# A change to a kernel

A Trainium2 kernel in Tile for eight cores. Each change is traced through the code before it is run; then its result is given, and at the end why.

## The inputs

From the reference program:

~~~python
kernel_name = 'mk_macaron_d1_jaxref_r4_16e6c2'
_drawn_inputs = setup_float32
def setup_float32(seed: int=0):
    np.random.seed(seed)
    _w = jnp.asarray
    def _L0_attn_setup():
        import jax, jax.numpy as jnp
        import numpy as np
        B, T, C = (4, 1024, 256)
        H = 16
        LS = 64
        EPS = 1e-06
        def rmsnorm(x, w):
            xf = x.astype(jnp.float32)
            y = xf * jax.lax.rsqrt(jnp.mean(xf * xf, axis=-1, keepdims=True) + EPS)
            return y.astype(x.dtype) * w
        key = jax.random.key(0)
        k1, k2, k3 = jax.random.split(key, 3)
        x = jax.random.normal(k1, (B, T, C), dtype=jnp.float32)
        w_qkv = jax.random.normal(k2, (C, 3 * C), dtype=jnp.float32) * (1.0 / np.sqrt(C))
        ln_w = jnp.ones((C,), dtype=jnp.float32)
        w_proj = jax.random.normal(k3, (C, C), dtype=jnp.float32) * (1.0 / np.sqrt(C))
        return {'x': x, 'w_qkv': w_qkv, 'ln_w': ln_w, 'w_proj': w_proj}
    _L0_attn_in = _L0_attn_setup()
    def _L0_ffn_setup():
        import jax, jax.numpy as jnp
        import numpy as np
        B, S, H = (4, 512, 256)
        E, K = (8, 2)
        I_R, I_S = (4 * H, 8 * H)
        CAP_FACTOR = 1.25
        SCALE = 1.0
        key = jax.random.key(0)
        ks = jax.random.split(key, 9)
        std = 0.02
        return {'x': jax.random.normal(ks[0], (B, S, H), jnp.float32), 'router_w': std * jax.random.normal(ks[1], (E, H), jnp.float32), 'rg': std * jax.random.normal(ks[2], (E, H, I_R), jnp.float32), 'ru': std * jax.random.normal(ks[3], (E, H, I_R), jnp.float32), 'rd': std * jax.random.normal(ks[4], (E, I_R, H), jnp.float32), 'sg': std * jax.random.normal(ks[5], (H, I_S), jnp.float32), 'su': std * jax.random.normal(ks[6], (H, I_S), jnp.float32), 'sd': std * jax.random.normal(ks[7], (I_S, H), jnp.float32)}
    _L0_ffn_in = _L0_ffn_setup()
    _d = {'L0_attn_x': _L0_attn_in['x'], 'L0_attn_w_qkv': _L0_attn_in['w_qkv'], 'L0_attn_ln_w': _L0_attn_in['ln_w'], 'L0_attn_w_proj': _L0_attn_in['w_proj'], 'L0_ffn_router_w': _L0_ffn_in['router_w'], 'L0_ffn_rg': _L0_ffn_in['rg'], 'L0_ffn_ru': _L0_ffn_in['ru'], 'L0_ffn_rd': _L0_ffn_in['rd'], 'L0_ffn_sg': _L0_ffn_in['sg'], 'L0_ffn_su': _L0_ffn_in['su'], 'L0_ffn_sd': _L0_ffn_in['sd']}
    _x0 = _d['L0_attn_x']
    _d['L0_attn_x'] = jax.random.normal(jax.random.fold_in(jax.random.key(0), 1), (2, 2048, 256), dtype=_x0.dtype)
    del _x0
    return _d
def setup_float32(seed=0):
    import zlib
    import numpy as np
    out = dict(_drawn_inputs(seed))
    spreads = {'L0_attn_ln_w': (1.0, 0.2)}
    factors = {'L0_ffn_router_w': 3.758, 'L0_ffn_rg': 3.293, 'L0_ffn_ru': 3.254, 'L0_ffn_rd': 3.248}
    for name, (base, spread) in spreads.items():
        noise = np.random.default_rng([zlib.crc32(name.encode()), seed]).standard_normal(out[name].shape)
        drawn = base * np.exp(spread * noise) if base else spread * noise
        out[name] = jnp.asarray(drawn.astype(out[name].dtype))
    for name, factor in factors.items():
        out[name] = (out[name] * factor).astype(out[name].dtype)
    return out
def setup_inputs():
    return {k: jnp.asarray(v).astype(jnp.bfloat16) for k, v in setup_float32(0).items()}
~~~

## The kernel

This version passes the check below. Parts that the changes do not touch are left out, as marked.

~~~python
from contextlib import nullcontext
import numpy as np
import ml_dtypes
import concourse.bass as bass
from concourse import mybir
from concourse.replica_groups import get_cc_xor_peer_info
F32 = mybir.dt.float32
BF = mybir.dt.bfloat16
FH = mybir.dt.float16
I32 = mybir.dt.int32
U32 = mybir.dt.uint32
ALU = mybir.AluOpType
ACTF = mybir.ActivationFunctionType
AX = mybir.AxisListType.X
GROUPS = [list(range(8))]
CORE = ("core_a", "core_b", "hbm")
EPS_LN = 1e-5
EPS_ATT = 1e-6
EPS_MOE = float(np.finfo(np.float32).eps)
NEG = -1e30
def input_shard_spec():
    return {
        "L0_attn_x": ("core_a", ("core_b", "hbm"), None),
        "L0_ffn_rg": (CORE, None, None),
        "L0_ffn_ru": (CORE, None, None),
        "L0_ffn_rd": (CORE, None, None),
    }
def _constants():
# ... lines 29 to 37 left out
    before = np.zeros((128, 15, 4, 8), np.float32)
# ... lines 39 to 47 left out
    causal = np.tile(causal1, (1, 8))
# ... lines 49 to 57 left out
    ca = np.concatenate([causal, basel.reshape(128, 1024), np.tile(caust, (1, 4))], axis=1).astype(
# ... lines 59 to 67 left out
    ebase = np.tile(640.0 * e8, 4)
# ... lines 69 to 80 left out
def kernel(tc, ins, outs):
# ... lines 82 to 95 left out
    ):
        with tc.high_priority():
            pid = nc.gpsimd.partition_id()
        xb = pp.tile([128, 4, 256], BF, name="xb")
# ... lines 100 to 102 left out
        cb = cp.tile([128, cb_np.shape[1]], BF, name="cb")
        nc.scalar.dma_start(out=cb[:], in_=cb_d[:, :])
        scr = cp.tile([128, 1], F32, name="scr")
        zeros = cp.tile([128, 512], BF, name="zeros")
        nc.vector.memset(zeros[:], 0.0)
        table = nc.scalar.activation(scr[:], zeros[:, 0:1], ACTF.Silu)
        cf = cp.tile([128, cf_np.shape[1]], F32, name="cf")
        ch = cp.tile([128, ch_np.shape[1]], FH, name="ch")
        lnw = cp.tile([128, 2], BF, name="lnw")
# ... lines 112 to 130 left out
        rw = cp.tile([8, 256], BF, name="rw")
        nc.sync.dma_start(out=rw[:], in_=ins["L0_ffn_router_w"][:, :])
        w_sg = wp.tile([128, 2, 2048], BF, name="w_sg")
        w_su = wp.tile([128, 2, 2048], BF, name="w_su")
        w_sd = wp.tile([128, 16, 256], BF, name="w_sd")
        w_rg = wp.tile([128, 2, 1024], BF, name="w_rg")
        w_ru = wp.tile([128, 2, 1024], BF, name="w_ru")
        w_rd = wp.tile([128, 8, 256], BF, name="w_rd")
        w_qkv = wp.tile([128, 2, 768], BF, name="w_qkv")
        w_pr = wp.tile([128, 2, 256], BF, name="w_pr")
        ca = cp.tile([128, ca_np.shape[1]], BF, name="ca")
# ... lines 142 to 150 left out
        def hold(w, src):
            nc.gpsimd.tensor_copy(w[(slice(0, 1), 0, slice(0, 1))], src)
        def load_routed(src):
            for w, n in ((w_rg, "rg"), (w_ru, "ru"), (w_rd, "rd")):
                hold(w, src)
                nc.sync.dma_start(out=w[:], in_=ins["L0_ffn_" + n][0].rearrange("(k p) i -> p k i", p=128))
        def load_rest(src):
            hold(w_sd, src)
            nc.sync.dma_start(out=w_sd[:], in_=ins["L0_ffn_sd"].rearrange("(k p) i -> p k i", p=128))
            hold(w_qkv, src)
            nc.sync.dma_start(out=w_qkv[:], in_=ins["L0_attn_w_qkv"].rearrange("(k p) i -> p k i", p=128))
            hold(w_pr, src)
            nc.sync.dma_start(out=w_pr[:], in_=ins["L0_attn_w_proj"].rearrange("(k p) i -> p k i", p=128))
            nc.gpsimd.tensor_copy(ca[0:1, 0:1], src)
            nc.sync.dma_start(out=ca[:], in_=ca_d[:, :])
        def warm(n):
            wps = ps.tile([128, 512], F32, name="wps", tag="gu", bufs=6)
            for _ in range(n):
                nc.tensor.matmul(wps[:], zeros[:, 0:128], zeros[:], start=True, stop=True)
        rwT = cp.tile([128, 2, 8], BF, name="rwT")
        rsum = cp.tile([128, 8], F32, name="rsum")
        osel = cp.tile([32, 4], BF, name="osel")
        before = cp.tile([32, 8, 32], BF, name="before")
        def router_setup():
            tp = ps.tile([128, 2, 8], BF, name="tp", tag="tp")
            for k in range(2):
                nc.tensor.transpose(tp[:, k, :], rw[:, k * 128 : (k + 1) * 128], ident[0:8, 0:8])
            nc.vector.tensor_copy(rwT[:], tp[:])
        def router_sums():
            rsp = ps.tile([128, 8], F32, name="rsp", tag="tp")
            for k in range(2):
                nc.tensor.matmul(rsp[:], ones, rwT[:, k, :], start=k == 0, stop=k == 1)
            nc.vector.tensor_copy(rsum[:], rsp[:])
        def core_setup():
            with tc.issue_after(pows[-1].ins):
                nc.gpsimd.tensor_copy(osel[:], oselc[:, bass.ds(pid * 4, 4)])
                nc.gpsimd.tensor_copy(
                    before[:].rearrange("p c x -> p (c x)"), beforec[:, bass.ds((7 - pid) * 32, 256)]
                )
        iotaw = cp.tile([128, 128, 8], FH, name="iotaw")
        hmask = cp.tile([128, 2, 8, 64], FH, name="hmask")
        lnq = cp.tile([128, 2], F32, name="lnq")
        vbd = pp.tile([128, 4, 2, 8, 2, 17], FH, name="vbd")
        every = pp.tile([128, 4, 8, 256], BF, name="every")
        def list_setup():
            nc.vector.tensor_copy(iotaw[:], iota0.unsqueeze(2).broadcast_to((128, 128, 8)))
        def late_setup():
            with tc.issue_after(pows[-1].ins):
                nc.gpsimd.memset(vbd[:], 0.0)
                nc.gpsimd.memset(vbd[0:64, :, :, :, 0, 16:17], 1.0)
                nc.gpsimd.memset(vbd[64:128, :, :, :, 1, 16:17], 1.0)
            nc.vector.tensor_tensor(lnq[:], lnw[:], lnw[:], ALU.mult)
            nc.vector.tensor_scalar(lnq[:], lnq[:], 0.25, None, ALU.mult)
            for k in range(2):
                nc.vector.tensor_scalar(
                    hmask[:, k].rearrange("p h c -> p (h c)"), hmaskc, lnq[:, k : k + 1], None, ALU.mult
                )
# ... lines 208 to 214 left out
        def powm(out_ap, in_ap, n):
            with tc.high_priority():
                pows.append(nc.gpsimd.tensor_tensor(out_ap, in_ap, mhalf[:, 0:n], ALU.pow))
        def ln_stats(xt, mv, tiles):
            for t in tiles:
                st = wk.tile([128, 6], F32, name="st", tag="st", bufs=4)
                nc.vector.bn_stats(st[:], xt[:, t, :])
                nc.vector.bn_aggr(mv[:, t, :], st[:])
        def ln_rstd(mv, rstd, t0, n):
            ve = wk.tile([128, n], F32, name="ve", tag="ve%d" % n, bufs=4)
            nc.vector.tensor_scalar(ve[:], mv[:, t0 : t0 + n, 1], EPS_LN, None, ALU.add)
            powm(rstd[:, t0 : t0 + n], ve[:], n)
        def ln_apply(xt, xln, mv, rstd, t, eng):
            return eng.tensor_scalar(
                xln, xt[:, t, :], mv[:, t, 0:1], rstd[:, t : t + 1], ALU.subtract, ALU.mult
            )
        def transposed(xln, xlnT, t):
            tp = ps.tile([128, 2, 128], FH, name="tp", tag="tp")
            for k in range(2):
                nc.tensor.transpose(tp[:, k, :], xln[:, t, k * 128 : (k + 1) * 128], identh)
            nc.scalar.copy(xlnT[:, :, t * 128 : (t + 1) * 128], tp[:])
        def glu(w_g, w_u, k_it, rhsT, n, hT):
            for it in range(k_it):
                s = slice(it * 128, (it + 1) * 128)
                gu = ps.tile([128, 2, 256], F32, name="gu", tag="gu", bufs=6)
                for w, o in ((w_g, gu[:, 0, :n]), (w_u, gu[:, 1, :n])):
                    for k in range(2):
                        nc.tensor.matmul(o, w[:, k, s], rhsT[:, k, :n], start=k == 0, stop=k == 1)
                a = wk.tile([128, 512], F32, name="a", tag="silu", bufs=5)
                nc.scalar.activation(a[:, :n], gu[:, 0, :n], ACTF.Silu)
                last = nc.vector.tensor_tensor(hT[:, it, :n], gu[:, 1, :n], a[:, :n], ALU.mult)
            return last
        def ffn(layer, xt, xln, xlnT, mv, rstd, xraw=None, front=None):
            L = str(layer)
            rows = nc.dram_tensor("rows" + L, (128, 8, 1024), FH)
            eo = nc.dram_tensor("eo" + L, (8, 128, 1280), BF)
            b48 = (128, 4, 8)
            b248 = (128, 2, 4, 8)
            lg = wk.tile([128, 4, 8], F32, name="lg")
            mx = pp.tile([128, 4, 8], F32, name="mx", tag="mx")
            is01 = pp.tile([128, 2, 4, 8], F32, name="is01", tag="is01")
            selT = pp.tile([32, 128], BF, name="selT", tag="selT")
            selA = pp.tile([32, 8, 128], BF, name="selA", tag="selA")
            hS = pp.tile([128, 16, 512], BF, name="hS", tag="hS")
            xg = pp.tile([128, 5, 256], FH, name="xg", tag="xg")
            idx = wk.tile([128, 2, 4], I32, name="idx")
            wv = wk.tile([128, 2, 4], F32, name="wv")
            d = {}
            def router_logits():
                lp = ps.tile([128, 4, 8], F32, name="lp", tag="tp")
                for t in range(4):
                    ts = slice(t * 128, (t + 1) * 128)
                    for k in range(2):
                        src = xlnT if xraw is None else xraw
                        nc.tensor.matmul(lp[:, t, :], src[:, k, ts], rwT[:, k, :], start=k == 0, stop=k == 1)
                d["lp"] = lp
            def router_offset():
                mw = wk.tile([128, 4, 8], F32, name="mw")
                nc.vector.tensor_tensor(
                    mw[:], mv[:, :, 0:1].broadcast_to(b48), rsum[:].unsqueeze(1).broadcast_to(b48), ALU.mult
                )
                d["mw"] = mw
            def router_top2():
# ... lines 278 to 281 left out
                mi = wk.tile([128, 4, 8], U32, name="mi")
# ... lines 283 to 292 left out
                sel = wk.tile([128, 4, 8], BF, name="sel")
                d["sel"] = sel
                nc.vector.tensor_tensor(sel[:], is01[:, 0], is01[:, 1], ALU.add)
            def selection_transposed():
                sel = d["sel"]
                sT = ps.tile([32, 128], F32, name="sT", tag="tp")
                nc.tensor.matmul(sT[:], sel[:].rearrange("p t e -> p (t e)"), ident, start=True, stop=True)
                nc.vector.tensor_copy(selT[:], sT[:])
# ... lines 301 to 317 left out
            def own_column():
                op = ps.tile([128, 8, 4], F32, name="op", tag="tp")
                for c in range(8):
                    nc.tensor.matmul(op[:, c, :], selA[:, c, :], osel[:], start=True, stop=True)
                own = wk.tile([128, 32], BF, name="own")
                nc.vector.tensor_copy(own[:], op[:].rearrange("p c t -> p (c t)"))
                d["own"] = own
            def own_places():
                own = d["own"]
                pp2 = ps.tile([128, 2, 32], F32, name="pp2", tag="tp")
                nc.tensor.matmul(pp2[:, 0, :], ones, own[:], start=True, stop=True)
                nc.tensor.matmul(pp2[:, 1, :], tri2, own[:], start=True, stop=True)
                scn = wk.tile([128, 32], F32, name="scn")
                nc.vector.tensor_tensor_scan(scn[:], scanm, pp2[:, 0, :], 0.0, ALU.mult, ALU.add)
                val = wk.tile([128, 32], I32, name="val")
                nc.vector.scalar_tensor_tensor(val[:], scn[:], 4095.0, pp2[:, 1, :], ALU.add, ALU.add)
                lo_i = wk.tile([128, 32], I32, name="lo_i")
                nc.vector.tensor_scalar(lo_i[:], val[:], 127, None, ALU.bitwise_and)
                hi = wk.tile([128, 32], I32, name="hi")
                nc.vector.tensor_scalar(hi[:], val[:], 7, None, ALU.arith_shift_right)
                lo = wk.tile([128, 32], FH, name="lo")
                nc.vector.tensor_copy(lo[:], lo_i[:])
                hoh = wk.tile([128, 5, 32], FH, name="hoh")
# ... lines 341 to 347 left out
                rh = wk.tile([128, 5, 32], FH, name="rh")
                nc.vector.tensor_tensor(rh[:], hoh[:], rowid.unsqueeze(1).broadcast_to(b532), ALU.mult)
                d["lo"], d["rh"] = lo, rh
                d["lp2"] = ps.tile([128, 5], F32, name="lp2", tag="tp")
            def one_hot(jb):
                oh = wk.tile([128, 128, 8], FH, name="oh", tag="oh", bufs=4)
                nc.vector.tensor_tensor(
                    oh[:],
                    iotaw[:],
                    d["lo"][:, jb * 8 : jb * 8 + 8].unsqueeze(1).broadcast_to((128, 128, 8)),
                    ALU.is_equal,
                )
                d["oh", jb] = oh
            def place(jb):
                for j in range(8 * jb, 8 * jb + 8):
                    nc.tensor.matmul(
                        d["lp2"][:], d["oh", jb][:, :, j % 8], d["rh"][:, :, j], start=j == 0, stop=j == 31
                    )
            def fetch():
                lst = wk.tile([128, 5], I32, name="lst")
# ... lines 368 to 379 left out
            def pe(it, c0=0, n=512, eng=None):
                s = slice(it * 128, (it + 1) * 128)
                if n == 256:
                    gu = ps.tile([128, 2, 256], F32, name="gu", tag="gu", bufs=6)
                    g, u = gu[:, 0, :], gu[:, 1, :]
                else:
                    g = ps.tile([128, 512], F32, name="g", tag="gu", bufs=6)[:]
                    u = ps.tile([128, 512], F32, name="u", tag="gu", bufs=6)[:]
                for w, o in ((w_sg, g), (w_su, u)):
                    for k in range(2):
                        nc.tensor.matmul(o, w[:, k, s], xlnT[:, k, c0 : c0 + n], start=k == 0, stop=k == 1)
                a = wk.tile([128, 512], F32, name="a", tag="silu", bufs=5)
                silus.append(nc.scalar.activation(a[:, :n], g, ACTF.Silu))
                if eng is not None:
                    us = wk.tile([128, 256], F32, name="us", tag="us", bufs=3)
# ... lines 395 to 398 left out
            def mul(it, c0=0, n=512):
                if (it, c0) not in ua:
                    return
                u, a = ua.pop((it, c0))
                nc.vector.scalar_tensor_tensor(hS[:, it, c0 : c0 + n], u, 0.5, a[:, :n], ALU.mult, ALU.mult)
            def token_scale():
                ms = wk.tile([128, 4], F32, name="ms")
                nc.vector.tensor_tensor(ms[:], rstd[:], rstd[:], ALU.mult)
                nc.vector.tensor_tensor(ms[:], ms[:], mv[:, :, 1], ALU.mult)
                nc.vector.tensor_scalar(ms[:], ms[:], EPS_MOE, None, ALU.add)
                r2 = wk.tile([128, 4], F32, name="r2")
                powm(r2[:], ms[:], 4)
                d["r2"] = r2
            def combine_weights():
                r2 = d["r2"]
                if xraw is not None:
                    nc.vector.tensor_tensor(r2[:], r2[:], rstd[:], ALU.mult)
                dd = wk.tile([128, 4], F32, name="dd")
                nc.vector.tensor_tensor(dd[:], mx[:, :, 0], mx[:, :, 1], ALU.subtract)
                nc.vector.tensor_tensor(dd[:], dd[:], r2[:], ALU.mult)
                th = wk.tile([128, 4], F32, name="th")
                nc.scalar.activation(th[:], dd[:], ACTF.Tanh, scale=0.5)
                hw = wk.tile([128, 2, 4], F32, name="hw")
                d["th"], d["hw"] = th, hw
            def carry():
                cap = ps.tile([32, 128], F32, name="cap", tag="tp")
                for c in range(8):
                    nc.tensor.matmul(cap[:], before[:, c, :], selA[:, c, :], start=c == 0, stop=c == 7)
                d["cap"] = cap
            def token_places():
                th, hw = d["th"], d["hw"]
                nc.vector.tensor_scalar(hw[:, 0], th[:], 0.25, 0.25, ALU.mult, ALU.add)
                nc.vector.tensor_scalar(hw[:, 1], th[:], -0.25, 0.25, ALU.mult, ALU.add)
                car = wk.tile([32, 1], F32, name="car")
                nc.vector.tensor_reduce(car[:], d["cap"][:], AX, ALU.add)
                posT = wk.tile([32, 128], F32, name="posT")
                nc.vector.tensor_tensor_scan(posT[:], onesf[0:32, :], selT[:], car[:], ALU.mult, ALU.add)
                posh = wk.tile([32, 128], FH, name="posh")
                nc.vector.tensor_scalar(posh[:], posT[:], -1.0, 1000.0, ALU.add, ALU.min)
                d["posh"] = posh
            def token_index():
                pt2 = ps.tile([128, 32], FH, name="pt2", tag="tp")
                nc.tensor.transpose(pt2[:], d["posh"][:], identh[0:32, 0:32])
                po = wk.tile([128, 32], I32, name="po")
                nc.vector.tensor_copy(po[:], pt2[:])
                hio = wk.tile([128, 32], I32, name="hio")
                nc.vector.tensor_scalar(hio[:], po[:], 7, None, ALU.arith_shift_right)
                va = wk.tile([128, 4, 8], F32, name="va")
                nc.vector.tensor_scalar(va[:].rearrange("p t e -> p (t e)"), po[:], 640.0, None, ALU.is_lt)
                r1 = wk.tile([128, 32], F32, name="r1")
                nc.vector.scalar_tensor_tensor(r1[:], hio[:], -639.0, ebase, ALU.mult, ALU.add)
                va2 = wk.tile([128, 2, 4, 8], F32, name="va2")
                nc.vector.tensor_tensor(va2[:], is01[:], va[:].unsqueeze(1).broadcast_to(b248), ALU.mult)
                ro = wk.tile([128, 4, 8], F32, name="ro")
# ... lines 453 to 455 left out
                vs = wk.tile([128, 2, 4], F32, name="vs")
                nc.vector.tensor_reduce(vs[:], va2[:], AX, ALU.add)
                rr = wk.tile([128, 2, 4, 8], F32, name="rr")
                nc.vector.tensor_tensor(rr[:], va2[:], ro[:].unsqueeze(1).broadcast_to(b248), ALU.mult)
                nc.vector.tensor_tensor(wv[:], d["hw"][:], vs[:], ALU.mult)
                idxf = wk.tile([128, 2, 4], F32, name="idxf")
# ... lines 462 to 466 left out
            def ahead(n, lag=3, eng=None):
                for _ in range(n):
                    pe(*half[done[0]], eng=eng)
                    done[0] += 1
                    behind(lag)
            def behind(lag):
                while done[1] < done[0] - lag:
                    mul(*half[done[1]])
                    done[1] += 1
# ... lines 476 to 561 left out
            def down(t, ks=range(16)):
                if ks[0] == 0:
                    acc[t] = ps.tile([128, 256], F32, name="dp", tag="gu", bufs=6)
# ... lines 565 to 574 left out
            def own_tokens():
                token_places()
                token_index()
                for t in range(4):
                    for i in range(2):
                        nc.gpsimd.tensor_scalar(wdiag[:, t, i, :], identh, wv[:, i, t : t + 1], None, ALU.mult)
            wdiag = pp.tile([128, 4, 2, 128], FH, name="wdiag", tag="wdiag")
            eos = pp.tile([128, 5, 256], BF, name="eos", tag="eos")
# ... lines 583 to 586 left out
            ) as cc:
                for ch_, (i0, ni) in enumerate(chunks):
                    n = ni * 128
                    xgT = wk.tile([128, 2, 256], FH, name="xgT", tag="xgT")
                    tp = ps.tile([128, 2, 256], FH, name="tp", tag="tp")
# ... lines 592 to 599 left out
                    hR = wk.tile([128, 8, 256], BF, name="hR", tag="hR")
                    last = glu(w_rg, w_ru, 8, xgT, n, hR)
                    for i in range(ni):
                        ep = ps.tile([128, 256], F32, name="ep", tag="gu", bufs=6)
# ... lines 604 to 621 left out
            def gather(t, only=None, yg=None):
                if yg is None:
                    yg = wk.tile([128, 2, 256], BF, name="yg", tag="yg", bufs=4)
                for i in range(2) if only is None else (only,):
                    gather_one(yg, i, t)
                return yg
            def gather_one(yg, i, t):
                nc.gpsimd.indirect_dma_start(
                    out=yg[:, i, :],
                    out_offset=None,
                    in_=eo_v,
                    in_offset=bass.IndirectOffsetOnAxis(ap=idx[:, i, t : t + 1], axis=0),
                )
            def combine(t, yg):
                for i in range(2):
                    nc.tensor.matmul(acc[t][:], wdiag[:, t, i, :], yg[:, i, :], start=False, stop=i == 1)
                return acc[t]
            def rest(n):
                ahead(min(n, total - done[0]), 1)
                behind(0)
            yield gather, combine, down, rest
        def tile_steps(t, h, xt, xnew, xlnT2):
# ... lines 644 to 656 left out
            xl = wk.tile([128, 1, 256], FH, name="xl", bufs=4)
            st = wk.tile([128, 6], F32, name="st", tag="st", bufs=4)
            ve = wk.tile([128, 1], F32, name="ve", tag="ve1", bufs=4)
# ... lines 660 to 675 left out
            tp = ps.tile([128, 2, 128], FH, name="tp", tag="tp")
# ... lines 677 to 679 left out
            xT = wk.tile([128, 2, 256], FH, name="xT", bufs=4)
# ... lines 681 to 686 left out
            qk = ps.tile([128, 512], F32, name="qk", tag="gu", bufs=6)
# ... lines 688 to 690 left out
            ssq = wk.tile([128, 2], F32, name="ssq", bufs=4)
            sqj = wk.tile([128, 256], BF, name="sqj", bufs=4)
# ... lines 693 to 697 left out
            rqk = wk.tile([128, 2], F32, name="rqk", bufs=4)
            nc.vector.tensor_scalar(ssq[:], ssq[:], 1.0 / 256, EPS_ATT, ALU.mult, ALU.add)
            yield "rqk", "G", 664, (("ssq",),), None, ()
            powm(rqk[:], ssq[:], 2)
            qn = wk.tile([128, 256], FH, name="qn", bufs=3)
            kn = wk.tile([128, 256], FH, name="kn", bufs=3)
            yield "qn", "D", 392, (("rqk",),), None, ()
            nc.vector.tensor_scalar(qn[:], qk[:, 0:256], rqk[:, 0:1], None, ALU.mult)
            yield "kn", "A", 358, (("qn",),), None, ("qk%d" % t,)
            nc.scalar.activation(kn[:], qk[:, 256:512], ACTF.Copy, scale=rqk[:, 1:2])
            yield "tq", "P", 264, (("kn",), ("qn",)), ("tp", "tq%d" % t), ()
            tq = ps.tile([128, 4, 128], FH, name="tq", tag="tp")
            for i in range(4):
                nc.tensor.transpose(
                    tq[:, i, :], (qn, kn)[i // 2][:, i % 2 * 128 : i % 2 * 128 + 128], identh
                )
            yield "qT", "A", 478, (("tq",),), None, ("tq%d" % t,)
            qkT = wk.tile([128, 4, 128], FH, name="qkT", bufs=4)
            nc.scalar.copy(qkT[:], tq[:])
            kbd = wk.tile([128, 2, 2, 8, 64], FH, name="kbd", bufs=3)
            nm = wk.tile([128, 16], F32, name="nm", bufs=4)
            S, ST = {}, {}
            h.update(kbd=kbd, qkT=qkT, ST=ST)
            for k in range(2):
                yield "kb%d" % k, "D", 602, (("qT",),), None, ()
                shape = (128, 2, 8, 64)
                nc.vector.tensor_tensor(
                    kbd[:, k],
                    qkT[:, 2 + k, :].rearrange("p (g c) -> p g c", g=2).unsqueeze(2).broadcast_to(shape),
                    hmask[:, k].unsqueeze(1).broadcast_to(shape),
                    ALU.mult,
                )
                yield "S%d" % k, "P", 635, (("kb%d" % k,),), ("gu", "S%d%d" % (k, t)), ()
                S[k] = ps.tile([128, 512], F32, name="S", tag="gu", bufs=6)
                nc.tensor.matmul(S[k][:], ident, causal, start=True, stop=False, skip_group_check=True)
                for g in range(2):
                    nc.tensor.matmul(
                        S[k][64 * g : 64 * g + 64, :],
                        qkT[:, k, 64 * g : 64 * g + 64],
                        kbd[:, k, g].rearrange("p h c -> p (h c)"),
                        start=False,
                        stop=True,
                        skip_group_check=True,
                    )
            for k in range(2):
                yield "nm%d" % k, "D", 598, (("S%d" % k,),), None, ("S%d%d" % (k, t),)
                nc.vector.tensor_reduce(
                    nm[:, 8 * k : 8 * k + 8], S[k][:].rearrange("p (h c) -> p h c", c=64), AX, ALU.max, negate=True
                )
            nmb = wk.tile([128, 2, 16], BF, name="nmb", bufs=4)
            yield "nb", "D", 290, (("nm1",), ("nm0",)), None, ()
            nc.vector.tensor_copy(nmb[:, 0, :], nm[:])
            nc.vector.tensor_tensor(nmb[:, 1, :], nm[:], nmb[:, 0, :], ALU.subtract)
            yield "nt", "P", 66, (("nb",),), ("tp", "nt%d" % t), ()
            nt = ps.tile([128, 128], F32, name="nt", tag="tp")
            nc.tensor.matmul(nt[64:96, :], nmb[:].rearrange("p a h -> p (a h)"), ident, start=True, stop=True)
            yield "ca", "A", 158, (("nt",),), None, ("nt%d" % t,)
            nc.scalar.copy(baser[64:96, t, :], nt[64:96, :])
            PT = wk.tile([128, 8, 128], FH, name="PT", bufs=3)
            for k in range(2):
                yield "U%d" % k, "P", 264, (("ca",), ("T%d" % k,)), None, ()
                for a in range(4):
                    nc.tensor.matmul(
                        ST[k][:, a, :], basel[:, 4 * k + a, :], baser[0:96, t, :], start=False, stop=True,
                        skip_group_check=True,
                    )
                yield "e%d" % k, "A", 478, (("U%d" % k,),), None, ("T%d%d" % (k, t),)
                nc.scalar.activation(PT[:, 4 * k : 4 * k + 4, :], ST[k][:], ACTF.Exp)
            yield "yp", "P", 357, (("e0",), ("e1",), ("vb",)), ("gu", "yp%d" % t), ()
            yp = ps.tile([128, 8, 34], F32, name="yp", tag="gu", bufs=6)
            for a in range(8):
                for g in range(2):
                    nc.tensor.matmul(
                        yp[64 * g : 64 * g + 64, a, :],
                        PT[:, a, 64 * g : 64 * g + 64],
                        vbd[:, t, g, a].rearrange("p h d -> p (h d)"),
                        start=True,
                        stop=True,
                    )
            ypv = yp[:].rearrange("p a (h d) -> p (a h) d", h=2)
            rec = wk.tile([128, 16], F32, name="rec", bufs=4)
            yield "rec", "D", 165, (("yp",),), None, ()
            nc.vector.reciprocal(rec[:], ypv[:, :, 16])
            y = wk.tile([128, 16, 16], FH, name="y", bufs=4)
            yield "y", "D", 335, (("rec",),), None, ("yp%d" % t,)
            nc.vector.tensor_tensor(
                y[:], ypv[:, :, 0:16], rec[:].unsqueeze(2).broadcast_to((128, 16, 16)), ALU.mult
            )
            yield "ty", "P", 132, (("y",),), ("tp", "ty%d" % t), ()
            ty = ps.tile([128, 2, 128], FH, name="ty", tag="tp")
            yf = y[:].rearrange("p h d -> p (h d)")
            for k in range(2):
                nc.tensor.transpose(ty[:, k, :], yf[:, k * 128 : (k + 1) * 128], identh)
            yield "yT", "A", 264, (("ty",),), None, ("ty%d" % t,)
            yT = wk.tile([128, 2, 128], FH, name="yT", bufs=4)
            nc.scalar.copy(yT[:], ty[:])
            if t == 3:
                yield "tab", "A", 1380, (("yT",),), None, ()
                nc.scalar.activation(scr[:], yT[:, 0, 0:1], ACTF.Silu)
            yield "op", "P", 262, (("yT",),), ("gu", "op%d" % t), ()
            op = ps.tile([128, 256], F32, name="op", tag="gu", bufs=6)
            for k in range(2):
                nc.tensor.matmul(op[:], yT[:, k, :], w_pr[:, k, :], start=k == 0, stop=k == 1)
            yield "x2", "D", 335, (("op",), ("x1",)), None, ("op%d" % t,)
            nc.vector.tensor_tensor(xnew[:, t, :], op[:], xt[:, t, :], ALU.add)
            st2 = wk.tile([128, 6], F32, name="st", tag="st", bufs=4)
            ve2 = wk.tile([128, 1], F32, name="ve", tag="ve1", bufs=4)
            yield "st2", "D", 331, (("x2",),), None, ()
            nc.vector.bn_stats(st2[:], xnew[:, t, :])
            yield "mv2", "D", 75, (("st2",),), None, ()
            nc.vector.bn_aggr(mvf[:, t, :], st2[:])
            yield "ve2", "D", 70, (("mv2",),), None, ()
            nc.vector.tensor_scalar(ve2[:], mvf[:, t : t + 1, 1], EPS_LN, None, ALU.add)
            yield "rs2", "G", 505, (("ve2",),), None, ()
            powm(rsf[:, t : t + 1], ve2[:], 1)
            yield "xm", "D", 323, (("rs2",),), None, ()
            ln_apply(xnew, xln[1][:, t, :], mvf, rsf, t, nc.vector)
            yield "tm", "P", 132, (("xm",),), ("tp", "tm%d" % t), ()
            tp2 = ps.tile([128, 2, 128], FH, name="tp", tag="tp")
            for k in range(2):
                nc.tensor.transpose(tp2[:, k, :], xln[1][:, t, k * 128 : (k + 1) * 128], identh)
            yield "xm2", "A", 264, (("tm",),), None, ("tm%d" % t,)
            nc.scalar.copy(xlnT2[:, :, t * 128 : (t + 1) * 128], tp2[:])
        def tile_copy(t, h, xt):
            yield "x1", "A", 264, (("xl",),), None, ("acc%d" % t,)
            nc.scalar.copy(xt[:, t, :], h["xp"][:])
        def tile_values(t, h):
            yield "vp", "P", 524, (("xT",),), ("gu", "vp%d" % t), ()
            vp = ps.tile([128, 2, 256], F32, name="vp", tag="gu", bufs=6)
            for g in range(2):
                for k in range(2):
                    nc.tensor.matmul(
                        vp[:, g, :],
                        h["xT"][:, k, g * 128 : (g + 1) * 128],
                        w_qkv[:, k, 512:768],
                        start=k == 0,
                        stop=k == 1,
                    )
            yield "vb", "A", 528, (("vp",),), None, ("vp%d" % t,)
            vv = vp[:].rearrange("p g (a h d) -> p (g a) h d", h=2, d=16)
            for hp in range(2):
                r = slice(64 * hp, 64 * hp + 64)
                nc.scalar.copy(
                    vbd[r, t, :, :, hp, 0:16].rearrange("p g a d -> p (g a) d"), vv[r, :, hp, :]
                )
        def tile_scores(t, h):
            for k in range(2):
                yield "T%d" % k, "P", 373, (("kb%d" % k,),), ("gu", "T%d%d" % (k, t)), ()
                ST = ps.tile([128, 4, 128], F32, name="ST", tag="gu", bufs=6)
                h["ST"][k] = ST
                for a in range(4):
                    for g in range(2):
                        nc.tensor.matmul(
                            ST[:, a, 64 * g : 64 * g + 64],
                            h["kbd"][:, k, g, 2 * a : 2 * a + 2, :].rearrange("p h c -> p (h c)"),
                            h["qkT"][:, k, 64 * g : 64 * g + 64],
                            start=a == 0 and g == 0,
                            stop=False,
                            skip_group_check=True,
                        )
        def interleave(streams, free, done, live):
            late = {"PA": 197, "PD": 193, "DP": 165, "DD": 60, "DG": 155, "GD": 70, "AP": 179, "AD": 141,
                    "AA": 60, "GA": 100, "DA": 128, "PP": 30, "GP": 100}
            room = {"gu": 6, "tp": 2}
            freed = {"gu": [0] * (room["gu"] - len(live)), "tp": [0, 0]}
            kind = {key: "gu" for key in live}
            heads = {}
            seen = 0
            for i, (gen, wait, _) in enumerate(streams):
                heads[i] = next(gen, None)
            while any(h is not None for h in heads.values()):
                best = None
                for i, h in heads.items():
                    if h is None:
                        continue
                    name, eng, ns, needs, takes, frees = h
                    start = free[eng]
                    for need in needs:
                        key = (streams[i][2], need[0])
                        if key not in done:
                            key = need[0]
                        if key not in done:
                            start = None
                            break
                        end, by = done[key]
                        start = max(start, end + (need[1] if len(need) > 1 else late.get(by + eng, 150)))
                    if start is None:
                        continue
                    if takes is not None:
                        if not freed[takes[0]]:
                            continue
                        start = max(start, min(freed[takes[0]]) + 150)
                    rank = (start + streams[i][1], i)
                    if best is None or rank < best[0]:
                        best = (rank, i, start)
                _, i, start = best
                name, eng, ns, needs, takes, frees = heads[i]
                if takes is not None:
                    freed[takes[0]].remove(min(freed[takes[0]]))
                    kind[takes[1]] = takes[0]
                free[eng] = start + ns
                i_ns = streams[i][2]
                done[(i_ns, name)] = (start + ns, eng)
                if (i_ns, name) in ((3, "tab"), (1, "xm2")):
                    seen += 1
                    if seen == 2:
                        done["*z"] = (start + ns, eng)
                if name[0] == "*":
                    done[name[1:]] = (start + ns, eng)
                for key in frees:
                    freed[kind[key]].append(start + ns)
                heads[i] = next(streams[i][0], None)
        x1 = pp.tile([128, 4, 256], F32, name="x1")
        x2 = pp.tile([128, 4, 256], F32, name="x2")
        x3 = pp.tile([128, 4, 256], BF, name="x3")
        xln = [pp.tile([128, 4, 256], FH, name="xln%d" % i) for i in range(2)]
        xlnT = [pp.tile([128, 2, 512], FH, name="xlnT%d" % i) for i in range(2)]
        mv = [pp.tile([128, 4, 2], F32, name="mv%d" % i) for i in range(3)]
        rstd = [pp.tile([128, 4], F32, name="rstd%d" % i) for i in range(3)]
        xraw = pp.tile([128, 2, 512], BF, name="xraw")
        def raw_transposed(t0, t1):
            for t in range(t0, t1):
                tp = ps.tile([128, 2, 128], BF, name="tp", tag="tp")
                for k in range(2):
                    nc.tensor.transpose(tp[:, k, :], xb[:, t, k * 128 : (k + 1) * 128], ident)
                nc.scalar.copy(xraw[:, :, t * 128 : (t + 1) * 128], tp[:])
        def start():
            warm(4)
            for h in range(2):
                ln_stats(xb, mv[0], range(2 * h, 2 * h + 2))
                ln_rstd(mv[0], rstd[0], 2 * h, 2)
            raw_transposed(0, 2)
            warm(1)
            router_setup()
            raw_transposed(2, 4)
            list_setup()
            router_sums()
        def normalise0(t0, t1):
            for t in range(t0, t1):
                ln_apply(xb, xln[0][:, t, :], mv[0], rstd[0], t, nc.vector)
        def transposed0(t0, t1):
            for t in range(t0, t1):
                transposed(xln[0], xlnT[0], t)
        gather0, combine0, down0, rest0 = next(ffn(0, xb, xln[0], xlnT[0], mv[0], rstd[0], xraw, (start, normalise0, transposed0)))
        x1p = {}
        yg0 = {t: gather0(t) for t in range(2)}
        with tc.manual_schedule(engines={mybir.EngineType.PE}):
            down0(0)
            down0(1)
            rest0(32)
        second = ffn(1, x2, xln[1], xlnT[1], mv[2], rstd[2])
        next(second)
        def first_rest():
            for t in range(2, 4):
                for i, ks in enumerate((range(5), range(5, 11), range(11, 16))):
                    name = ("*dp%d" if i == 2 else "dp%%d%d" % i) % t
                    yield name, "P", 750, (), ("gu", "acc%d" % t) if i == 0 else None, ()
                    down0(t, ks)
        def second_ahead():
            for i in range(8):
                yield "z%d" % i, "P", 525, (("*z",),), None, ()
                second.send(1)
        engines = {
            mybir.EngineType.PE,
            mybir.EngineType.DVE,
            mybir.EngineType.Activation,
            mybir.EngineType.Pool,
        }
        hs = [{} for _ in range(4)]
        with tc.manual_schedule(engines=engines):
            interleave(
                [(tile_steps(t, hs[t], x1, x2, xlnT[1]), 0, t) for t in range(4)]
                + [(tile_copy(t, hs[t], x1), 200, t) for t in range(4)]
                + [(tile_values(t, hs[t]), 100, t) for t in range(4)]
                + [(tile_scores(t, hs[t]), 100, t) for t in range(4)]
                + [(first_rest(), 200, 4), (second_ahead(), 200, 5)],
                {"P": 61550, "A": 61900, "D": 62500, "G": 61540},
                {"g0": (61000, "G"), "g1": (62900, "G")},
                ("acc0", "acc1"),
            )
        gather1, combine1, down1, rest1 = second.send(0)
        ov = out.rearrange("b s c -> (b s) c").rearrange("(r t p) c -> p t r c", r=8, p=128)
        order = tc.manual_schedule
        both = {mybir.EngineType.PE, mybir.EngineType.DVE}
        def finish_tile(t, yg):
            xp = combine1(t, yg)
            nc.vector.tensor_tensor(x3[:, t, :], xp[:], x2[:, t, :], ALU.add)
        def deliver(tiles):
            n = len(tiles)
            own = every[:, tiles[0] : tiles[-1] + 1]
            with tc.collective(replica_groups=GROUPS, shared_outs=[own], sems=n, stream="out%d" % tiles[0]) as cc:
                for arm in tc.SwitchCoreId([mybir.EngineType.Pool, mybir.EngineType.SP], n=256):
                    rank = arm.logical % 8
                    peer = get_cc_xor_peer_info(arm.logical, rank, node_id_4=arm.node_id_4)
                    for i, t in enumerate(tiles):
                        cc.remote_dma(
                            every[:, t, rank, :],
                            x3[:, t, :],
                            remote_sem=cc.sems[i],
                            pid=peer.peer_pid,
                            routing_id=peer.peer_routing_id,
                            dma_engine_mask=peer.peer_dma_mask,
                        )
                    if rank == 0:
                        total = 0
                        for r in range(8):
                            src = get_cc_xor_peer_info(arm.logical + r, r, node_id_4=arm.node_id_4)
                            total += src.peer_dma_mask.bit_count()
                        for i, t in enumerate(tiles):
                            cc.wait_inc(cc.sems[i], total, acquire=[every[:, t]])
                        for t in tiles:
                            for h in range(2):
                                rs = slice(4 * h, 4 * h + 4)
                                nc.sync.dma_start(out=ov[:, t, rs], in_=every[:, t, rs])
        ygs = {t: gather1(t) for t in range(3)}
        with order(engines=both):
            down1(0)
            down1(1)
            rest1(32)
            finish_tile(0, ygs[0])
            down1(2)
        deliver([0])
        ygs[3] = gather1(3)
        with order(engines=both):
            finish_tile(1, ygs[1])
            down1(3)
            finish_tile(2, ygs[2])
            finish_tile(3, ygs[3])
        deliver([1, 2, 3])
~~~

## The check

Each version is built for the chip and then run in the instruction-level simulator with its race detector on. The run must end, and the outputs must be finite and agree with the reference within bounds. A version can fail by a data race, a semaphore race, a deadlock, NaN or inf, wrong values, a read of memory that it has not written, or a refusal by the build. The simulator fills memory that was never written with NaN and refuses most reads of bytes that still belong to an earlier tile. Tile gives a tile its slot at its first write; tiles of one tag take their slots in the order in which the code first writes them, while other ready work may be reordered; a deadlock over slots is found when the kernel is built.

## Change 1, to the kernel above

~~~diff
--- before.py
+++ after.py
@@ -966,7 +966,7 @@
         hs = [{} for _ in range(4)]
         with tc.manual_schedule(engines=engines):
             interleave(
-                [(tile_steps(t, hs[t], x1, x2, xlnT[1]), 0, t) for t in range(4)]
+                [(tile_steps(t, hs[t], x1, x2, xlnT[1]), 300 - 100 * t, t) for t in range(4)]
                 + [(tile_copy(t, hs[t], x1), 200, t) for t in range(4)]
                 + [(tile_values(t, hs[t]), 100, t) for t in range(4)]
                 + [(tile_scores(t, hs[t]), 100, t) for t in range(4)]
~~~

### Trace

1. The diff has one hunk, in the list passed to `interleave`. The second member of each `tile_steps` tuple goes from 0 to `300 - 100 * t`: 300, 200, 100 and 0 for tiles 0 to 3. No buffer, shape, index, bank, semaphore or tag is renamed. What can move is the order in which the generators emit, under `tc.manual_schedule`, on PE, DVE, Activation and Pool, and with it the order of first writes in tags such as `gu`, `tp`, `kbd`, `qn`, `kn` and `PT`.

2. Where does the number go? `heads[i] = next(gen, None)` ignores it. It is read only in `rank = (start + streams[i][1], i)`. It is not added to `start`, so `free[eng] = start + ns` and `done` are not shifted by it directly. Tile 0 against tile 3 gives a maximum handicap of 300 modelled ns. The value is a plain int and unpacks in `(gen, wait, _)`.

3. Can a step now be emitted before its producer? The test `if key not in done: start = None` sits ahead of the rank. Tile 0: `kn` still needs `qn`, `S0` needs `kb0`, `U0` needs `ca` and `T0`, `yp` needs `e0`, `e1` and `vb`. Tile 3 has the same lists. Inside one generator, the code order holds. No rank can beat a missing need, so these cross-stream reads keep their writer earlier in program order.

4. Do the Python handles exist in time? `tile_scores` reads `h["kbd"]`, `h["qkT"]` and `h["ST"]`. The call `h.update(kbd=kbd, qkT=qkT, ST=ST)` runs before `kb0` is yielded, and `T0` needs `kb0`. `ST[k]` is read in `U`, which needs `T`. `h["xT"]` is read by `vp` after `xT`; the line that stores it is left out, but its need is printed.

5. What order flips? `T0` and `T1` carry 100. Before, `S0` and `S1` carried 0 and led. Now for tile 0 `S` carries 300 and for tile 1 200, so at equal start `T` leads; tile 2 ties at 100 and its lower index keeps `S` first; tile 3 keeps `S` first. Does this matter to data? `T` writes its own `ST` tile with `start=a == 0 and g == 0`, while `S` starts its own with the causal matmul. Two live tiles never share a bank, so neither start clears the other's bits, whose clearing the Trainium skill limits to the bank and written quadrants.

6. Can `gu` run dry? Room is 6, with `acc0` and `acc1` live, so 4 are free at the start; `acc2` and `acc3` come from `first_rest`. A take passes only if `freed[takes[0]]` is non-empty, so takes never outrun emitted frees. A dead end would be two tiles each holding `S0`, `T0` and `T1`: six slots, with both `S1` waiting and `nm0` emitted only after `S1`. Then `best` stays None and its unpacking fails.

7. Is that state near? Tile 0 starts from `g0` at 61000 and tile 1 from `g1` at 62900, 1900 apart. `S1` and `T1` of tile 0 are ready together after `kb1`; `T1` costs 373, so `S1` is pushed by about 400. Tile 1 must still finish `kb0`, 602, and then `S0` and `kb1` before holding three slots. A 300 handicap does not span that lead, and slots of `qk`, `vp` and `acc` return through `kn`, `vb` and `x1`, which need no further `gu`. The exact times depend on omitted steps, so the state is remote rather than excluded.

8. Among the tags the model does not count, `kbd`, `qn`, `kn` and `PT` have 3 slots for 4 tiles. The fourth `kb0` needs an earlier tile's `S1` and `T1` to be done; the fourth `e0` needs an earlier `yp`. Tile 3 also waits for the `dp` work, three steps of 750 for tile 2 and three for tile 3 on PE, so it trails tile 0 by several thousand ns. A gain of 300 leaves `T1` of tile 0 emitted first.

9. `z` steps take unmodelled `gu` slots. They need `*z`, set once both `(3, "tab")` and `(1, "xm2")` are emitted. Tiles 0, 2 and 3 can then want at most an `op` each if in that late phase; `send` is partly left out. The printed lines give no cycle there.

10. Weighing: dependencies are carried by need lists and tile tracking, and only ranks move. The riskiest new order is `T1` ahead of `S1` for tiles 0 and 1 under six `gu` slots; `if not freed[takes[0]]` and the stagger of tiles close it as far as the printed lines show. A slot deadlock is the residual risk. The forecast is a pass.

Verdict before the run: it passes the check (chance of passing: 75 in 100).

### Result

The version read memory that it had not written, or went out of bounds.

~~~text
concourse.bass_interp.WorkerFailure: Worker process crashed during simulation: 1 (exit code 1), 2 (exit code 1), 3 (exit code 1), 4 (exit code 1), 5 (exit code 1), 6 (exit code 1), 7 (exit code 1), 8 (exit code 1)
Worker 1 raised RuntimeError: Attempt to read data for sbuf tensor xlnT1_160 (id: 38) accessed memory that's partially uninitialized
(The other workers' errors are in this exception's `raised`, and on stderr.)
~~~

## Trying a fix

The message says that worker 1 read `xlnT1`, the tile `xlnT[1]`, while part of it was unwritten; the other workers' errors are cut. Its four column blocks are written one by one by the `xm2` steps, tile t filling columns 128t to 128t+127. The `z` steps read it through `pe`; likely `c0` is 0 and `n` 256 there, so they read the blocks of tiles 0 and 1. Their only need is `*z`, set after `(3, "tab")` and `(1, "xm2")`. Nothing names tile 0: that its `xm2` came before tile 1's rested on rank alone. `300 - 100 * t` handicaps tile 0 by 100 more than tile 1, so `z0` can be emitted before tile 0's writer. The repair makes `*z` count `(0, "xm2")` too; this keeps the new ranks.

~~~diff
--- before.py
+++ after.py
@@ -899,7 +899,7 @@
                 i_ns = streams[i][2]
                 done[(i_ns, name)] = (start + ns, eng)
-                if (i_ns, name) in ((3, "tab"), (1, "xm2")):
+                if (i_ns, name) in ((3, "tab"), (0, "xm2"), (1, "xm2")):
                     seen += 1
-                    if seen == 2:
+                    if seen == 3:
                         done["*z"] = (start + ns, eng)
                 if name[0] == "*":
~~~

Each of the three keys is emitted once, so `seen` reaches 3 exactly once and `z0` then follows both writers of columns 0 to 255. No tile's steps need a `z`, so no cycle of needs arises. The `z` steps still take `gu` slots that the model does not count, but now only after tile 0 has finished its `op`. What remains is a slot deadlock from the new ranks, or a left-out line that also relies on the order of the tiles. Chance of passing: 86 in 100.

The patched version passed the check.

The run confirms that naming tile 0's `xm2` in the gate is enough for the check; the patched version was not run on a chip. The patch cures the fault, since `*z` now waits for both writers, and it keeps every offset of the change. It gives up only emitting a `z` step before tile 0's `xm2`. That `c0` is 0 and `n` 256 in those steps remains a guess at left-out lines, though the pass fits it.

## Why change 1 failed

Between streams, `interleave` enforces only the listed needs and its slot counts, and a read emitted before its writer gets no dependency on it. The first half is in the code: `if key not in done` looks at the needs of a step and at nothing that its body reads.

Before the change, with all `tile_steps` offsets at 0, the emission order alone put tile 0's write ahead of the gate. A chip would compute wrong values: its matmul would take stale SBUF bytes, and the later write would come too late.

The trace in hindsight. Step 9 went wrong. It named the gate and even allowed tile 0 to be unfinished afterwards, but asked only about `gu` slots. It never asked which columns `second.send(1)` reads, or which tile's `xm2` fills them.

Step 3 is true of the reads that it lists, but it stopped there. "No rank can beat a missing need" covers only needs that are listed, and its examples left out the `z` stream, whose need omitted tile 0. Step 10 then made the general error in "dependencies are carried by need lists and tile tracking": the dependency of `z0` on tile 0's `xm2` was carried by neither once `z0` was emitted first.

Step 7 took `g0` and `g1` as the starts of tiles 0 and 1, though the steps that use them are left out, and argued from a 1900 ns lead. Steps 7 and 8 also treated 300 as a single shift, but `rank` adds the offset at every choice, so lost turns can add up. The slot deadlock that step 10 ranked as the residual risk did not occur: the failing version was itself built and crashed only in simulation, and the patched version passed with the same offsets.

To carry over. When a change alters priorities in an emission scheduler of this kind, list for each gate every tile that the gated read touches, and check that each writer is bound to come before the gate, by name, through a chain of needs or by the code order of one stream, instead of relying on the usual order.
